# A change to a kernel

A Trainium2 kernel in raw Bass. Each change is traced through the code before it is run; then its result is given, and at the end why.

## The inputs

The reference program's inputs, by name, type and shape:

~~~text
x: float32 [32, 256, 128]
adj: float32 [32, 256, 256]
L0_gnn_w_se: float32 [3, 128]
L0_gnn_b_se: float32 [3]
L0_gnn_conv1_w: float32 [128, 128, 1]
L0_gnn_bn1_g: float32 [128]
L0_gnn_bn1_b: float32 [128]
L0_gnn_bn1_m: float32 [128]
L0_gnn_bn1_v: float32 [128]
L0_gnn_conv2_w: float32 [128, 128, 17]
L0_gnn_bn2_g: float32 [128]
L0_gnn_bn2_b: float32 [128]
L0_gnn_bn2_m: float32 [128]
L0_gnn_bn2_v: float32 [128]
L0_gnn_w_msg: float32 [128, 128]
L0_gnn_b_msg: float32 [128]
L0_gnn_w_ih: float32 [384, 256]
L0_gnn_b_ih: float32 [384]
L0_gnn_w_hh: float32 [384, 128]
L0_gnn_b_hh: float32 [384]
~~~

## The kernel

This version passes the check below. Parts that the changes do not touch are left out, as marked.

~~~python
from contextlib import ExitStack
import numpy as np
import concourse.bass as bass
from concourse import mybir
ALU = mybir.AluOpType
ACT = mybir.ActivationFunctionType
F32 = mybir.dt.float32
F32R = mybir.dt.float32r
P = 128
B = 32
N = 256
TAPS = 17
# ... lines 13 to 16 left out
C = GB * N
# ... lines 18 to 21 left out
CH = 512
NC = C // CH
MB = N // P
# ... lines 25 to 33 stand in the diff
PRODUCTS = [
    (H3, S0123, True), (D2, S02, True), (D3, S13, False),
    (E1, S01, True), (F0, 0, True), (F1, 1, False),
    (E3, S23, False), (F2, 2, False), (F3, 3, False),
# ... lines 38 to 40 left out
KAL, KCL, KAR, KCR, KNL, KNR, KNM = range(14, 21)
SEL, IDN = 21, 21 + P
NCST = 21 + 2 * P
ISD1, ISD2, SC1, SC2, SH1, SH2, TM1, TM2, BR, BZ, BH, BSE, BL, BRR, NSC2 = range(15)
# ... lines 45 to 50 stand in the diff
        def sb(name, shape, dt=F32):
            return ctx.enter_context(nc.sbuf_tensor(name, shape, dt))
        def sem(name):
            return ctx.enter_context(nc.semaphore(name))
        x = sb("x", [P, C])
        xs = sb("xs", [P, 2, CH])
        x_hi, x_lo = sb("x_hi", [P, C], F32R), sb("x_lo", [P, C], F32R)
# ... lines 58 to 64 stand in the diff
        w_hi, w_lo = sb("w_hi", [P, NW, P], F32R), sb("w_lo", [P, NW, P], F32R)
        z_hi, z_lo = sb("z_hi", [P, ZW], F32R), sb("z_lo", [P, ZW], F32R)
        last_tap = sb("last_tap", [P, 1, P])
        cst = sb("cst", [P, NCST])
        vec = sb("vec", [P, NVEC])
        selb = sb("selb", [3, P])
        bse = sb("bse", [3, 1])
        bmsg = sb("bmsg", [2, P])
        bmsg_r = sb("bmsg_r", [2, P], F32R)
        ones_r = sb("ones_r", [2, P], F32R)
        L, R = sb("L", [P, 2, N], F32R), sb("R", [P, 2, N], F32R)
        msg = sb("msg", [P, 2, MB, P])
        m_hi, m_lo = sb("m_hi", [P, C], F32R), sb("m_lo", [P, C], F32R)
        c_hi, c_lo = sb("c_hi", [P, C], F32R), sb("c_lo", [P, C], F32R)
        r, z, hn = sb("r", [P, 2, CH]), sb("z", [P, 2, CH]), sb("hn", [P, 2, CH])
        stats = sb("stats", [P, C // P, 6])
        mv = sb("mv", [P, C // P, 2])
        rstd = sb("rstd", [P, C // P])
# ... lines 83 to 109 stand in the diff
        u_done, sq_ready, usum_done = sem("u_done"), sem("sq_ready"), sem("usum_done")
        lrhi_ready, lr_ready = sem("lrhi_ready"), sem("lr_ready")
# ... lines 112 to 118 stand in the diff
        r_ready, hn_ready, z_ready, n_ready = sem("r_ready"), sem("hn_ready"), sem("z_ready"), sem("n_ready")
        gated_ready, narg_ready, diff_ready, f_ready = (
            sem("gated_ready"), sem("narg_ready"), sem("diff_ready"), sem("f_ready"))
        turn_done, y_ready = sem("turn_done"), sem("y_ready")
        stats_ready, mv_ready, rstd_ready, out_ready = (
            sem("stats_ready"), sem("mv_ready"), sem("rstd_ready"), sem("out_ready"))
        block = ctx.enter_context(nc.Block())
        def chunk(t, k):
# ... lines 127 to 140 stand in the diff
        def _(sp):
            def load_x(g, k):
                sp.dma_start(chunk(x, k), xt_d[g, :, k * CH:(k + 1) * CH]).then_inc(x_loaded[k], 16)
            def load_xs(g, k):
                sp.dma_start(xs[:, k % 2], xt_d[g, :, k * CH:(k + 1) * CH]).then_inc(xs_loaded[k % 2], 16)
            def load_xn(g, k):
                sp.dma_start(xn[:, NB * k:NB * k + NB, :],
                             xn_d[g, :, NB * k:NB * k + NB, :]).then_inc(xn_loaded[k], 16)
            def load_adj(g, pair):
                sp.dma_start(adj[:, pair % 2], adj_d[g, pair]).then_inc(adj_loaded[pair % 2], 16)
            def store(g, k):
                sp.wait_ge(out_ready, 4 * g + k + 1)
                sp.dma_start(out_d[g, :, NB * k:NB * k + NB, :],
                             xn[:, NB * k:NB * k + NB, :]).then_inc(out_stored[k], 16)
            def adj_rest(g):
# ... lines 156 to 176 stand in the diff
                load_xn(0, k)
            adj_rest(0)
            with sp.Fori(0, NG - 1) as g:
                for s in range(2):
                    sp.wait_ge(x_ready, 4 * g + s + 3)
                    load_xs(g + 1, s)
                    sp.wait_ge(a_ready, 8 * g + 2 * s + 6)
                    load_adj(g + 1, s)
                for k in range(NC):
                    if k < 2:
                        sp.wait_ge(x_ready, 4 * g + k + 5)
                        load_xs(g + 1, k + 2)
                    sp.wait_ge(diff_ready, 4 * g + k + 1)
# ... lines 190 to 193 left out
                for k in range(NC):
                    sp.wait_ge(out_stored[k], 16 * g + 16)
# ... lines 196 to 198 left out
            for k in range(NC):
                sp.wait_ge(out_stored[k], 16 * NG)
        @block.tensor
        def _(pe):
# ... lines 203 to 208 left out
            def conv1(g, k):
                pe.wait_ge(x_ready, 4 * g + k + 1)
                if k >= 2:
                    pe.wait_ge(h_ready, 4 * g + k - 1)
                three(conv1_bank[k % 2][:, :], w_hi[:, W1, :], w_lo[:, W1, :], chunk(x_hi, k), chunk(x_lo, k),
                      True, True).then_inc(conv1_done, 1)
            def u_rows(g, q):
                if q == 1:
                    pe.wait_ge(lrhi_ready, 2 * g + 1)
                pe.wait_ge(x_ready, 4 * g + 2 * q + 2)
                for i in range(4):
                    b = 4 * q + i
                    s = slice(96 - 32 * i, ZW - 32 * i)
                    last = three(u_bank[:, 0:N], z_hi[:, s], z_lo[:, s], x_hi[:, b * N:(b + 1) * N],
                                 x_lo[:, b * N:(b + 1) * N], i == 0, False)
                last.then_inc(u_done, 1)
# ... lines 225 to 227 left out
            def messages(g, b):
                if b >= 1:
                    pe.wait_ge(msg_ready, 8 * g + b)
                pe.wait_ge(x_ready, 4 * g + b // 2 + 1)
                rows = bmsg_r[:, :].rearrange("p (o d) -> p o d", o=1).broadcast_to([2, MB, P])
                mm(msg_bank[:, 0:MB * P], ones_r[:, :], rows, start=True)
                for mb in range(MB):
                    cols = msg_bank[:, mb * P:(mb + 1) * P]
                    mm(cols, nodes(x_hi, b, mb), w_hi[:, WMSG, :])
                    mm(cols, nodes(x_hi, b, mb), w_lo[:, WMSG, :])
                    last = mm(cols, nodes(x_lo, b, mb), w_hi[:, WMSG, :], stop=(mb == MB - 1))
                last.then_inc(msg_done, 1)
            def distances(g, b):
# ... lines 241 to 245 left out
                for mb in range(MB):
                    last = mm(dist_bank[b % 2][:, mb * N:(mb + 1) * N], L[rows, q, mb * P:(mb + 1) * P],
                              R[rows, q, :], start=True, stop=True)
                last.then_inc(dist_done, 1)
            def gather(g, b):
# ... lines 251 to 253 left out
                if b % 2 == 0:
                    if pair < 2:
                        pe.wait_ge(h_ready, 4 * g + pair + 3)
                    else:
                        pe.wait_ge(m_ready, 4 * g + pair - 1)
                for mb in range(MB):
                    last = mm(nmp_bank[pair % 2][:, (b % 2) * N:(b % 2 + 1) * N], msg[:, b % 2, mb, :],
                              A[:, b % 2, mb * N:(mb + 1) * N], start=(mb == 0), stop=(mb == MB - 1))
                last.then_inc(nmp_done, 1)
# ... lines 263 to 273 stand in the diff
                    else:
                        pe.wait_ge(prod_used, 6 * g + (n - 2) - (n - 2) // 3)
                for t in range(TG + extra):
                    w = 4 * t if t == TG else (4 * t + f if f < 4 else TAPS + TG * (f - 4) + t)
                    vh, vl = (V[:, slot, :].rearrange("p (b j) -> p b j", b=GB)[:, :, t:t + NI]
                              for V in (V_hi, V_lo))
                    last = three(conv2_bank[n % 2][:, :], cw_hi[:, w, :], cw_lo[:, w, :], vh, vl, t == 0,
                                 t == TG + extra - 1)
                last.then_inc(conv2_done, 1)
            def mix_stage(g, first):
# ... lines 284 to 289 stand in the diff
                    if n == 0:
                        u_rows(g, 1)
# ... lines 292 to 298 left out
            def gates(g, k):
                xk, mk, ck = ((chunk(a, k), chunk(b, k)) for a, b in ((x_hi, x_lo), (m_hi, m_lo), (c_hi, c_lo)))
                def part(out, w, v, start=False, stop=False):
                    return three(out[:, :], w_hi[:, w, :], w_lo[:, w, :], v[0], v[1], start, stop)
                if k >= 1:
                    pe.wait_ge(r_ready, 4 * g + k)
                part(r_bank, HHR, xk, start=True)
                if k >= 1:
                    pe.wait_ge(hn_ready, 4 * g + k)
# ... lines 308 to 310 left out
                part(z_bank, HHZ, xk, start=True).then_inc(gx_done, 1)
# ... lines 312 to 314 left out
                if k >= 1:
                    part(r_bank, ICR, ck, stop=True).then_inc(rhn_done, 1)
# ... lines 317 to 319 left out
                if k == 0:
                    pe.wait_ge(c_ready, 4 * g + 4)
                    part(r_bank, ICR, ck, stop=True).then_inc(rhn_done, 1)
                part(in_bank, ICN, ck, stop=True)
                part(z_bank, ICZ, ck, stop=True).then_inc(zin_done, 1)
            def turn(g, k):
                pe.wait_ge(f_ready, 4 * g + k + 1)
                if k >= 2:
                    pe.wait_ge(y_ready, 4 * g + k - 1)
                for j in range(NB):
                    last = nc.tensor.transpose(turn_bank[k % 2][:, j * P:(j + 1) * P],
                                               r[:, k % 2, j * P:(j + 1) * P], cst[:, IDN:IDN + P])
                last.then_inc(turn_done, 1)
            def gru_stage(g, last):
                for k in range(NC):
                    gates(g, k)
                    if k >= 1:
# ... lines 337 to 349 stand in the diff
            gru_stage(NG - 1, True)
        @block.scalar
        def _(act):
# ... lines 353 to 362 stand in the diff
                dst = H[:, :, :].rearrange("p c (b j) -> p b c j", b=GB)[:, 2 * k:2 * k + 2, :, JP:JP + NI]
                nc.scalar.activation(dst, src, ACT.Relu, bias=v(SH1), scale=v(SC1)).then_inc(h_ready, 1)
# ... lines 365 to 367 left out
            def operands(g, q):
                act.wait_ge(usum_done, 2 * g + q + 1)
                u = u_bank[:, 0:N]
                for dst in (VL[:, q, 0:N], L[:, q, :]):
                    nc.scalar.activation(dst, u, ACT.Identity, bias=v(BL), scale=cst[:, KAL:KAL + 1])
                for dst in (VR[:, q, 0:N], R[:, q, :]):
                    last = nc.scalar.activation(dst, u, ACT.Identity, bias=v(BRR), scale=cst[:, KAR:KAR + 1])
                last.then_inc(lrhi_ready, 1)
# ... lines 376 to 382 left out
                act.wait_ge(dist_done, 8 * g + b + 1)
                nc.scalar.activation(A[:, b % 2, :], dist_bank[b % 2][:, :], ACT.Exp).then_inc(exp_ready, 1)
# ... lines 385 to 399 stand in the diff
                                     bias=(v(SH2) if j == 0 else 0.0), scale=v(SC2)).then_inc(s_ready, 1)
            def relu2(g, c):
                act.wait_ge(t_ready, 4 * g + c + 1)
                nc.scalar.activation(phase(c_hi, c), inner(c), ACT.Relu).then_inc(chi_ready, 1)
            def mix_stage(g):
                squares(g, 0)
# ... lines 406 to 411 stand in the diff
                    if b == 1:
                        squares(g, 1)
# ... lines 414 to 416 left out
                    if b == 2:
                        operands(g, 1)
# ... lines 419 to 427 left out
            def gru_stage(g, last):
                for k in range(NC):
                    if not last:
                        split_x(g + 1, k, False)
                    act.wait_ge(rhn_done, 4 * g + k + 1)
# ... lines 433 to 438 stand in the diff
                    nc.scalar.activation(hn[:, k % 2, :], hn[:, k % 2, :], ACT.Tanh,
# ... lines 440 to 472 stand in the diff
                mix_stage(g + 1)
            gru_stage(NG - 1, True)
        @block.gpsimd
        def _(pool):
            def rsqrt(dst, src, eps, n):
                shape = [P, dst.shape[1]]
                nc.gpsimd.tensor_tensor(dst, src, eps.broadcast_to(shape), ALU.add).then_inc(eps_added, 1)
# ... lines 480 to 483 left out
            steps = [0]
            def step(dst, a, b, op):
                nc.gpsimd.tensor_tensor(dst, a, b, op).then_inc(pool_step, 1)
                steps[0] += 1
                pool.wait_ge(pool_step, steps[0])
# ... lines 489 to 491 left out
            pool.wait_ge(cst_loaded, 16)
# ... lines 493 to 500 left out
            nc.gpsimd.tensor_tensor(vec[:, BH:BH + 1], cst[:, BHN:BHN + 1], half_c, ALU.mult).then_inc(vec_ready, 1)
# ... lines 502 to 507 left out
        def _(dve):
            steps = [0]
            def step(ins):
                steps[0] += 1
                ins.then_inc(setup_step, 1)
                dve.wait_ge(setup_step, steps[0])
            def v(c):
                return vec[:, c:c + 1]
            def con(c, n=P):
                return cst[0:n, c:c + 1]
            TT, TS, STT = nc.vector.tensor_tensor, nc.vector.tensor_scalar, nc.vector.scalar_tensor_tensor
            def setup_small():
                rows = H[:, :, :].rearrange("p c (b j) -> p (c b) j", b=GB)
                nc.vector.memset(rows[:, :, 0:JP], 0.0)
                nc.vector.memset(rows[:, :, JP + NI:J], 0.0)
# ... lines 523 to 543 stand in the diff
                STT(v(BL), v(BSE), con(KAL), con(KCL), ALU.mult, ALU.add)
                step(STT(v(BRR), v(BSE), con(KAR), con(KCR), ALU.mult, ALU.add))
                step(TS(v(NSC2), v(SC2), -1.0, None, ALU.mult))
# ... lines 547 to 597 stand in the diff
                STT(R[:, q, :], f32(R[:, q, :]), con(KNR), VR[:, q, 0:N], ALU.mult, ALU.add).then_inc(lr_ready, 1)
            def mask(g, b):
                if b % 2 == 0:
                    dve.wait_ge(adj_loaded[b // 2 % 2], 32 * g + 16 * (b // 4) + 16)
                dve.wait_ge(exp_ready, 8 * g + b + 1)
                TT(A[:, b % 2, :], A[:, b % 2, :], adj[:, b // 2 % 2, b % 2].rearrange("p m n -> p (m n)"),
                   ALU.mult).then_inc(a_ready, 1)
            def sums_lo(g, pair):
                dve.wait_ge(mhi_ready, 4 * g + pair + 1)
                TT(chunk(m_lo, pair), nmp_bank[pair % 2][:, :], f32(chunk(m_hi, pair)),
                   ALU.subtract).then_inc(m_ready, 1)
            def product(g, j, side):
# ... lines 610 to 615 stand in the diff
            def conv_sum(g, c):
                j, side = 1 + c // 2, c % 2
                t, p1 = inner(c), grid(P1[:, side, :])
                dve.wait_ge(prod_used, 6 * g + 2 * j + side + 1)
                if c < 2:
                    TT(t, p1, t, ALU.add).then_inc(t_step, 1)
                    dve.wait_ge(t_step, 4 * g + 2 * c + 1)
                    TT(t, t, phase(x, c), ALU.add).then_inc(t_ready, 1)
                    TT(p1, p1, phase(x, c + 2), ALU.add).then_inc(t_step, 1)
                else:
                    dve.wait_ge(t_step, 4 * g + 2 * (c - 2) + 2)
                    TT(t, p1, t, ALU.subtract).then_inc(t_ready, 1)
            def conv_lo(g, c):
                dve.wait_ge(chi_ready, 4 * g + c + 1)
                STT(phase(c_lo, c), inner(c), 0.0, f32(phase(c_hi, c)), ALU.max, ALU.subtract).then_inc(c_ready, 1)
            def rows(k):
                return xn[:, NB * k:NB * k + NB, :]
            def residual(g, k):
                dve.wait_ge(turn_done, 4 * g + k + 1)
                dve.wait_ge(xn_loaded[k], 16 * g + 16)
                STT(rows(k), rows(k), 4.0, turn_bank[k % 2][:, :].rearrange("p (a d) -> p a d", a=NB), ALU.mult,
                    ALU.add).then_inc(y_ready, 1)
            def norm_stats(g, k):
                dve.wait_ge(y_ready, 4 * g + k + 1)
                for j in range(NB):
                    last = nc.vector.bn_stats(stats[:, NB * k + j, :], rows(k)[:, j, :])
                last.then_inc(stats_ready, 1)
            def norm_mean(k):
                for j in range(NB * k, NB * k + NB):
                    last = nc.vector.bn_aggr(mv[:, j, :], stats[:, j, :])
                last.then_inc(mv_ready, 1)
            def normalise(g, k):
                dve.wait_ge(rstd_ready, 4 * g + k + 1)
                for j in range(NB):
                    y, n = rows(k)[:, j, :], NB * k + j
                    last = TS(y, y, mv[:, n, 0:1], rstd[:, n:n + 1], ALU.subtract, ALU.mult)
                last.then_inc(out_ready, 1)
            def mix_stage(g, prev):
# ... lines 654 to 695 stand in the diff
            def gru_stage(g, last):
# ... lines 697 to 751 stand in the diff
                mix_stage(g + 1, g)
            gru_stage(NG - 1, True)
def constants():
    con = np.zeros((P, 7), np.float32)
# ... lines 756 to 769 left out
    con[1, KNM - KAL] = -1
    return con, sel, selb, np.eye(P, dtype=np.float32)
def kernel(**inputs):
# ... lines 773 to 775 left out
    x, adj = a["x"], a["adj"]
# ... lines 777 to 786 stand in the diff
    con, sel, selb, idn = constants()
    arrays = {
# ... lines 789 to 791 left out
        "wsm": np.concatenate(blocks, axis=1),
        "wcv": a["conv2_w"].transpose(1, 2, 0),
        "cst": np.concatenate([np.stack(par, axis=1), con, sel, idn], axis=1),
# ... lines 795 to 806 left out
~~~

## The check

Each version is built for the chip and then run in the instruction-level simulator with its race detector on. The run must end, and the outputs must be finite and agree with the reference within bounds. A version can fail by a data race, a semaphore race, a deadlock, NaN or inf, wrong values, a read of memory that it has not written, or a refusal by the build. The simulator fills memory that was never written with NaN and refuses most reads of bytes that still belong to an earlier tile.

## Change 1, to the kernel above

~~~diff
--- before.py
+++ after.py
@@ -25,9 +25,9 @@
 NB = CH // P
 TG = TAPS // 4
 SL = GB * J
-QS = SL // 2
+QS = SL // NC
 STACK = 20
-F0, F1, F2, F3, D2, D3, E1, E3, H3 = range(9)
+D2, D3, H3, F0, F1, F2, F3, E1, E3 = range(9)
 NS = 9
 S01, S02, S13, S23, S0123 = range(4, 9)
 NSUM = 5
@@ -45,6 +45,7 @@
 NVEC = 15
 W1, WMSG, HHR, HHZ, HHN, ICR, ICZ, ICN, IMR, IMZ, IMN = range(11)
 NW = 11
+SM = 3 + 2 * P
 ZW = 224
 def build(nc, xt_d, xn_d, adj_d, wsm_d, wcv_d, cst_d, bmsg_d, bse_d, selb_d, out_d):
     with ExitStack() as ctx:
@@ -58,7 +59,7 @@
         xn = sb("xn", [P, C // P, P])
         adj = sb("adj", [P, 2, 2, MB, N])
         H = sb("H", [P, PH, SL])
-        EF = sb("EF", [P, 10, QS])
+        EF = sb("EF", [P, 2, 10, QS])
         V_hi, V_lo = sb("V_hi", [P, NS, SL], F32R), sb("V_lo", [P, NS, SL], F32R)
         cw_hi = sb("cw_hi", [P, TAPS + NSUM * TG, P], F32R)
         cw_lo = sb("cw_lo", [P, TAPS + NSUM * TG, P], F32R)
@@ -83,27 +84,30 @@
         pconst = sb("pconst", [P, 4])
         A = r
         VL, VR = z, hn
-        ef = EF[:, :, :].rearrange("p a b -> p (a b)")
-        P1 = ef[:, 0:2 * CH].rearrange("p (c n) -> p c n", c=2)
-        S = ef[:, 2 * CH:4 * CH].rearrange("p (c n) -> p c n", c=2)
+        ef = EF[:, :, :, :].rearrange("p u a b -> p (u a b)")
+        S = ef[:, 0:2 * CH].rearrange("p (c n) -> p c n", c=2)
+        P1 = ef[:, 2 * CH:4 * CH].rearrange("p (c n) -> p c n", c=2)
         wraw = ef[:, 0:NW * P + 3]
         taps = xn
-        tapsum = x[:, :].rearrange("p (s g o) -> p s g o", s=4, g=TG)
+        tapsum = [x[:, i * CH:(i + 1) * CH].rearrange("p (g o) -> p g o", g=TG) for i in range(4)]
+        tapsum.append(z[:, 1, :].rearrange("p (g o) -> p g o", g=TG))
+        x_first = r
         bank = [ctx.enter_context(nc.psum_tensor(f"bank{i}", [P, CH], F32)) for i in range(8)]
         conv1_bank = nmp_bank = [bank[0], bank[1]]
         u_bank, dist_bank, msg_bank = bank[2], [bank[3], bank[4]], bank[5]
         r_bank, z_bank, in_bank, hn_bank = bank[2], bank[3], bank[4], bank[5]
         conv2_bank = turn_bank = [bank[6], bank[7]]
         x_loaded = [sem(f"x_loaded{k}") for k in range(NC)]
+        x_first_loaded = [sem(f"x_first_loaded{s}") for s in range(2)]
         xs_loaded = [sem(f"xs_loaded{s}") for s in range(2)]
         xn_loaded = [sem(f"xn_loaded{k}") for k in range(NC)]
         adj_loaded = [sem(f"adj_loaded{s}") for s in range(2)]
         out_stored = [sem(f"out_stored{k}") for k in range(NC)]
-        cst_loaded, small_loaded, bias_loaded, taps_loaded = (
-            sem("cst_loaded"), sem("small_loaded"), sem("bias_loaded"), sem("taps_loaded"))
+        cst_loaded, bias_loaded, taps_loaded = sem("cst_loaded"), sem("bias_loaded"), sem("taps_loaded")
+        small_loaded = [sem("small_loaded0"), sem("small_loaded1")]
         pconst_ready, eps_added, pool_step = sem("pconst_ready"), sem("eps_added"), sem("pool_step")
         vec_ready, bse_spread, setup_step = sem("vec_ready"), sem("bse_spread"), sem("setup_step")
-        whi_ready, small_ready = sem("whi_ready"), sem("small_ready")
+        whi_ready, small_ready, gatesw_ready = sem("whi_ready"), sem("small_ready"), sem("gatesw_ready")
         tapsum_ready, cwhi_ready, cw_ready = sem("tapsum_ready"), sem("cwhi_ready"), sem("cw_ready")
         xhi_ready, x_ready = sem("xhi_ready"), sem("x_ready")
         conv1_done, h_ready = sem("conv1_done"), sem("h_ready")
@@ -112,7 +116,8 @@
         msg_done, msg_ready = sem("msg_done"), sem("msg_ready")
         dist_done, exp_ready, a_ready = sem("dist_done"), sem("exp_ready"), sem("a_ready")
         nmp_done, mhi_ready, m_ready = sem("nmp_done"), sem("mhi_ready"), sem("m_ready")
-        e_ready, ef_ready, vhi_ready, v_ready = sem("e_ready"), sem("ef_ready"), sem("vhi_ready"), sem("v_ready")
+        d_ready, vahi_ready, va_ready = sem("d_ready"), sem("vahi_ready"), sem("va_ready")
+        e_ready, ef_ready, vbhi_ready, vb_ready = sem("e_ready"), sem("ef_ready"), sem("vbhi_ready"), sem("vb_ready")
         conv2_done, s_ready, prod_used = sem("conv2_done"), sem("s_ready"), sem("prod_used")
         t_step, t_ready, chi_ready, c_ready = sem("t_step"), sem("t_ready"), sem("chi_ready"), sem("c_ready")
         gx_done, rhn_done, zin_done = sem("gx_done"), sem("rhn_done"), sem("zin_done")
@@ -127,14 +132,16 @@
             return t[:, k * CH:(k + 1) * CH]
         def nodes(t, b, mb):
             return t[:, b * N + mb * P:b * N + (mb + 1) * P]
-        def half(t, s, q):
-            return t[:, s, q * QS:(q + 1) * QS]
+        def part(t, s, k):
+            return t[:, s, k * QS:(k + 1) * QS]
         def phase(t, c):
             return t[:, :].rearrange("p (b c i) -> p c b i", b=GB, c=PH)[:, c]
         def inner(c):
             return H[:, c, :].rearrange("p (b j) -> p b j", b=GB)[:, :, JP:JP + NI]
         def grid(t):
             return t.rearrange("p (b i) -> p b i", b=GB)
+        def odd_e(k):
+            return EF[:, k % 2, 0:4, :].rearrange("p (a two) j -> p a two j", two=2)[:, :, 1, :]
         def f32(ap):
             return ap.bitcast(F32)
         @block.sync
@@ -156,21 +163,21 @@
                 for pair in range(2, 4):
                     sp.wait_ge(a_ready, 8 * g + 2 * pair - 2)
                     load_adj(g, pair)
-            sp.dma_start(wraw, wsm_d[:, :]).then_inc(small_loaded, 16)
+            sp.dma_start(wraw[:, 0:SM], wsm_d[:, 0:SM]).then_inc(small_loaded[0], 16)
+            load_xs(0, 0)
             sp.dma_start(cst[:, :], cst_d[:, :]).then_inc(cst_loaded, 16)
-            load_xs(0, 0)
             load_xs(0, 1)
             sp.dma_start(bse[:, :], bse_d[:, :]).then_inc(bias_loaded, 16)
             sp.dma_start(selb[:, :], selb_d[:, :]).then_inc(bias_loaded, 16)
             sp.dma_start(bmsg[:, :], bmsg_d[:, :]).then_inc(bias_loaded, 16)
+            for k in (2, 3):
+                sp.dma_start(x_first[:, k - 2], xt_d[0, :, k * CH:(k + 1) * CH]).then_inc(x_first_loaded[k - 2], 16)
             sp.dma_start(taps[:, :, :], wcv_d[:, 0:TAPS - 1, :]).then_inc(taps_loaded, 16)
             sp.dma_start(last_tap[:, :, :], wcv_d[:, TAPS - 1:TAPS, :]).then_inc(taps_loaded, 16)
-            for k in range(2, NC):
-                sp.wait_ge(x_ready, k - 1)
-                load_xs(0, k)
             load_adj(0, 0)
+            sp.dma_start(wraw[:, SM:], wsm_d[:, SM:]).then_inc(small_loaded[1], 16)
             load_adj(0, 1)
-            sp.wait_ge(cw_ready, 1)
+            sp.wait_ge(cw_ready, 4)
             for k in range(NC):
                 load_x(0, k)
             for k in range(NC):
@@ -263,11 +270,13 @@
             def conv2(g, n, first):
                 slot, f, extra = PRODUCTS[n]
                 if n == 0:
-                    pe.wait_ge(v_ready, 2 * g + 2)
-                    if first:
-                        pe.wait_ge(cw_ready, 1)
-                    else:
-                        pe.wait_ge(y_ready, 4 * g)
+                    pe.wait_ge(va_ready, 4 * g + 4)
+                if n == 3:
+                    pe.wait_ge(vb_ready, 4 * g + 4)
+                if first and n < 4:
+                    pe.wait_ge(cw_ready, n + 1)
+                if not first and n < 2:
+                    pe.wait_ge(y_ready, 4 * g + n - 1)
                 if n >= 2:
                     if (n - 2) % 3 == 0:
                         pe.wait_ge(s_ready, 3 * g + (n - 2) // 3 + 1)
@@ -284,6 +293,8 @@
                 u_rows(g, 0)
                 messages(g, 0)
                 u_squares(g, 0)
+                if not first:
+                    turn(g - 1, NC - 1)
                 distances(g, 0)
                 for n in range(NP):
                     conv2(g, n, first)
@@ -337,13 +348,15 @@
                         turn(g, k - 1)
                     if not last:
                         conv1(g + 1, k)
-                turn(g, NC - 1)
+                if last:
+                    turn(g, NC - 1)
             pe.wait_ge(bias_loaded, 48)
             mm(bank[2][:, 0:1], selb[:, :], bse[:, :], start=True, stop=True).then_inc(bse_spread, 1)
             pe.wait_ge(small_ready, 1)
             for k in range(NC):
                 conv1(0, k)
             mix_stage(0, True)
+            pe.wait_ge(gatesw_ready, 1)
             with pe.Fori(0, NG - 1) as g:
                 gru_stage(g, False)
                 mix_stage(g + 1, False)
@@ -353,10 +366,15 @@
             def v(c):
                 return vec[:, c:c + 1]
             def split_x(g, k, first):
-                act.wait_ge(xs_loaded[k % 2], 32 * g + 16 * (k // 2) + 16)
+                if first and k >= 2:
+                    act.wait_ge(x_first_loaded[k - 2], 16)
+                    src = x_first[:, k - 2]
+                else:
+                    act.wait_ge(xs_loaded[k % 2], 32 * g + 16 * (k // 2) + (16 if first else 0))
+                    src = xs[:, k % 2]
                 if not first:
                     act.wait_ge(gx_done, 4 * g + k - 3)
-                nc.scalar.activation(chunk(x_hi, k), xs[:, k % 2, :], ACT.Copy).then_inc(xhi_ready, 1)
+                nc.scalar.activation(chunk(x_hi, k), src, ACT.Copy).then_inc(xhi_ready, 1)
             def relu1(g, k):
                 act.wait_ge(conv1_done, 4 * g + k + 1)
                 src = conv1_bank[k % 2][:, :].rearrange("p (b c i) -> p b c i", b=2, c=PH)
@@ -385,15 +403,20 @@
             def sums_hi(g, pair):
                 act.wait_ge(nmp_done, 8 * g + 2 * pair + 2)
                 nc.scalar.activation(chunk(m_hi, pair), nmp_bank[pair % 2][:, :], ACT.Copy).then_inc(mhi_ready, 1)
-            def transformed_hi(g, q):
-                act.wait_ge(ef_ready, 2 * g + q + 1)
-                nc.scalar.activation(V_hi[:, F0:D3 + 1, q * QS:(q + 1) * QS], EF[:, 4:10, :],
-                                     ACT.Copy).then_inc(vhi_ready, 1)
-                nc.scalar.activation(V_hi[:, E1:E3 + 1, q * QS:(q + 1) * QS],
-                                     EF[:, 0:4, :].rearrange("p (a two) j -> p a two j", two=2)[:, :, 1, :], ACT.Copy)
-                nc.scalar.activation(half(V_hi, H3, q), half(H, 3, q), ACT.Copy).then_inc(vhi_ready, 1)
+            def early_hi(g, k):
+                act.wait_ge(h_ready, 4 * g + k + 1)
+                nc.scalar.activation(part(V_hi, H3, k), part(H, 3, k), ACT.Copy)
+                act.wait_ge(d_ready, 4 * g + k + 1)
+                nc.scalar.activation(V_hi[:, D2:D3 + 1, k * QS:(k + 1) * QS], EF[:, k % 2, 8:10, :],
+                                     ACT.Copy).then_inc(vahi_ready, 1)
+            def late_hi(g, k):
+                act.wait_ge(ef_ready, 4 * g + k + 1)
+                nc.scalar.activation(V_hi[:, F0:F3 + 1, k * QS:(k + 1) * QS], EF[:, k % 2, 4:8, :], ACT.Copy)
+                nc.scalar.activation(V_hi[:, E1:E3 + 1, k * QS:(k + 1) * QS], odd_e(k), ACT.Copy).then_inc(vbhi_ready, 1)
             def shared(g, j):
                 act.wait_ge(conv2_done, NP * g + 3 * j + 1)
+                if j == 0:
+                    act.wait_ge(vb_ready, 4 * g + 3)
                 if j == 2:
                     act.wait_ge(prod_used, 6 * g + 2)
                 nc.scalar.activation(S[:, j % 2, :], conv2_bank[(3 * j) % 2][:, :], ACT.Identity,
@@ -406,6 +429,7 @@
                 message(g, 0)
                 operands(g, 0)
                 weights(g, 0)
+                late_hi(g, 3)
                 for b in range(1, GB + 1):
                     if b in (1, 4, 7):
                         shared(g, b // 3)
@@ -433,6 +457,8 @@
                     nc.scalar.activation(r[:, k % 2, :], r_bank[:, :], ACT.Tanh, bias=v(BR), scale=0.5).then_inc(r_ready, 1)
                     nc.scalar.activation(hn[:, k % 2, :], hn_bank[:, :], ACT.Identity, bias=v(BH),
                                          scale=0.5).then_inc(hn_ready, 1)
+                    if not last and k >= 1:
+                        late_hi(g + 1, k - 1)
                     act.wait_ge(zin_done, 4 * g + k + 1)
                     nc.scalar.activation(z[:, k % 2, :], z_bank[:, :], ACT.Tanh, bias=v(BZ), scale=0.5).then_inc(z_ready, 1)
                     act.wait_ge(narg_ready, 4 * g + k + 1)
@@ -440,33 +466,30 @@
                                          bias=cst[:, BIN:BIN + 1]).then_inc(n_ready, 1)
                     if not last:
                         relu1(g + 1, k)
-                        if k == 2:
-                            transformed_hi(g + 1, 0)
-                if not last:
-                    transformed_hi(g + 1, 1)
-            act.wait_ge(small_loaded, 16)
-            nc.scalar.activation(w_hi[:, 0:2, :], wraw[:, 0:2 * P].rearrange("p (a b) -> p a b", b=P),
+                        early_hi(g + 1, k)
+            act.wait_ge(small_loaded[0], 16)
+            nc.scalar.activation(w_hi[:, 0:2, :], wraw[:, 3:SM].rearrange("p (a b) -> p a b", b=P),
                                  ACT.Copy).then_inc(whi_ready, 1)
-            nc.scalar.activation(w_hi[:, 2:, :], wraw[:, 2 * P:NW * P].rearrange("p (a b) -> p a b", b=P),
-                                 ACT.Copy).then_inc(whi_ready, 1)
-            for k in range(2):
+            for k in range(NC):
                 split_x(0, k, True)
             act.wait_ge(vec_ready, 1)
             for k in range(NC):
-                if k >= 2:
-                    split_x(0, k, True)
-            for k in range(NC):
                 relu1(0, k)
-            transformed_hi(0, 0)
+            sums = cw_hi[:, TAPS:, :].rearrange("p (s g) o -> p s g o", g=TG)
             act.wait_ge(taps_loaded, 32)
-            nc.scalar.activation(cw_hi[:, 0:TAPS - 1, :], taps[:, :, :], ACT.Copy)
             nc.scalar.activation(cw_hi[:, TAPS - 1:TAPS, :], last_tap[:, :, :], ACT.Copy).then_inc(cwhi_ready, 1)
-            transformed_hi(0, 1)
-            sums = cw_hi[:, TAPS:, :].rearrange("p (s g) o -> p s g o", g=TG)
             act.wait_ge(tapsum_ready, 1)
-            nc.scalar.activation(sums[:, 0:4], tapsum, ACT.Copy).then_inc(cwhi_ready, 1)
-            act.wait_ge(tapsum_ready, 2)
-            nc.scalar.activation(sums[:, 4:5], tapsum[:, 1:2], ACT.Copy).then_inc(cwhi_ready, 1)
+            nc.scalar.activation(sums[:, 4], tapsum[4], ACT.Copy).then_inc(cwhi_ready, 1)
+            act.wait_ge(small_loaded[1], 16)
+            nc.scalar.activation(w_hi[:, 2:, :], wraw[:, SM:].rearrange("p (a b) -> p a b", b=P),
+                                 ACT.Copy).then_inc(whi_ready, 1)
+            for k in range(NC):
+                early_hi(0, k)
+            for s in (1, 2, 0, 3):
+                nc.scalar.activation(sums[:, s], tapsum[s], ACT.Copy).then_inc(cwhi_ready, 1)
+            nc.scalar.activation(cw_hi[:, 0:TAPS - 1, :], taps[:, :, :], ACT.Copy).then_inc(cwhi_ready, 1)
+            for k in range(NC - 1):
+                late_hi(0, k)
             mix_stage(0)
             with act.Fori(0, NG - 1) as g:
                 gru_stage(g, False)
@@ -523,21 +546,18 @@
                 nc.vector.memset(f32(z_hi[:, :]), 0.0)
                 nc.vector.memset(f32(ones_r[:, :]), 1.0)
                 step(nc.vector.memset(f32(z_lo[:, :]), 0.0))
-                dve.wait_ge(small_loaded, 16)
-                ws = wraw[:, NW * P:NW * P + 3].rearrange("p (o s) -> p o s", o=1).broadcast_to([P, 4, 3])
+                dve.wait_ge(small_loaded[0], 16)
+                ws = wraw[:, 0:3].rearrange("p (o s) -> p o s", o=1).broadcast_to([P, 4, 3])
                 zh, zl = (t[:, 96:116].rearrange("p (q s) -> p q s", q=4)[:, :, 0:3] for t in (z_hi, z_lo))
                 step(nc.vector.tensor_copy(zh, ws))
                 TT(zl, ws, f32(zh), ALU.subtract)
-                for n, (a, b) in enumerate(((0, 2), (2, NW))):
-                    dve.wait_ge(whi_ready, n + 1)
-                    last = TT(w_lo[:, a:b, :], wraw[:, a * P:b * P].rearrange("p (a b) -> p a b", b=P),
-                              f32(w_hi[:, a:b, :]), ALU.subtract)
-                    if n == 0:
-                        dve.wait_ge(bias_loaded, 48)
-                        dve.wait_ge(cst_loaded, 16)
-                        step(nc.vector.tensor_copy(bmsg_r[:, :], bmsg[:, :]))
-                        STT(bmsg_r[:, :], f32(bmsg_r[:, :]), con(KNM, 2), bmsg[:, :], ALU.mult, ALU.add)
-                last.then_inc(small_ready, 1)
+                dve.wait_ge(bias_loaded, 48)
+                dve.wait_ge(cst_loaded, 16)
+                step(nc.vector.tensor_copy(bmsg_r[:, :], bmsg[:, :]))
+                STT(bmsg_r[:, :], f32(bmsg_r[:, :]), con(KNM, 2), bmsg[:, :], ALU.mult, ALU.add)
+                dve.wait_ge(whi_ready, 1)
+                TT(w_lo[:, 0:2, :], wraw[:, 3:SM].rearrange("p (a b) -> p a b", b=P), f32(w_hi[:, 0:2, :]),
+                   ALU.subtract).then_inc(small_ready, 1)
                 dve.wait_ge(bse_spread, 1)
                 step(nc.vector.tensor_copy(v(BSE), bank[2][:, 0:1]))
                 dve.wait_ge(vec_ready, 1)
@@ -547,51 +567,55 @@
             def setup_sums():
                 dve.wait_ge(taps_loaded, 32)
                 t = taps[:, :, :].rearrange("p (g k) o -> p g k o", k=4)
-                for s, a, b in ((S01, 0, 1), (S02, 0, 2), (S13, 1, 3), (S23, 2, 3)):
-                    last = TT(tapsum[:, s - 4], t[:, :, a, :], t[:, :, b, :], ALU.add)
-                last.then_inc(tapsum_ready, 1)
-            def setup_taps_lo():
-                dve.wait_ge(cwhi_ready, 1)
-                TT(cw_lo[:, 0:TAPS - 1, :], taps[:, :, :], f32(cw_hi[:, 0:TAPS - 1, :]), ALU.subtract)
-                TT(cw_lo[:, TAPS - 1:TAPS, :], last_tap[:, :, :], f32(cw_hi[:, TAPS - 1:TAPS, :]), ALU.subtract)
-            def setup_sums_lo():
-                lo, hi = (c[:, TAPS:, :].rearrange("p (s g) o -> p s g o", g=TG) for c in (cw_lo, cw_hi))
-                dve.wait_ge(cwhi_ready, 2)
-                TT(lo[:, 0:4], tapsum, f32(hi[:, 0:4]), ALU.subtract).then_inc(setup_step, 1)
-                steps[0] += 1
-                dve.wait_ge(setup_step, steps[0])
-                TT(tapsum[:, 1], tapsum[:, 0], tapsum[:, 3], ALU.add).then_inc(tapsum_ready, 1)
-                dve.wait_ge(cwhi_ready, 3)
-                TT(lo[:, 4], tapsum[:, 1], f32(hi[:, 4]), ALU.subtract).then_inc(cw_ready, 1)
-            def split_x(g, k):
+                for s, a, b in ((S01, 0, 1), (S23, 2, 3), (S02, 0, 2), (S13, 1, 3)):
+                    last = TT(tapsum[s - 4], t[:, :, a, :], t[:, :, b, :], ALU.add)
+                step(last)
+                TT(tapsum[4], tapsum[0], tapsum[3], ALU.add).then_inc(tapsum_ready, 1)
+            def setup_gates_lo():
+                dve.wait_ge(whi_ready, 2)
+                TT(w_lo[:, 2:, :], wraw[:, SM:].rearrange("p (a b) -> p a b", b=P), f32(w_hi[:, 2:, :]),
+                   ALU.subtract).then_inc(gatesw_ready, 1)
+            lo_sums, hi_sums = (c[:, TAPS:, :].rearrange("p (s g) o -> p s g o", g=TG) for c in (cw_lo, cw_hi))
+            def setup_sum_lo(s, n):
+                dve.wait_ge(cwhi_ready, n)
+                return TT(lo_sums[:, s], tapsum[s], f32(hi_sums[:, s]), ALU.subtract)
+            def setup_taps_lo(a, b, n):
+                dve.wait_ge(cwhi_ready, n)
+                src = taps[:, a:b, :] if b < TAPS else last_tap[:, :, :]
+                return TT(cw_lo[:, a:b, :], src, f32(cw_hi[:, a:b, :]), ALU.subtract)
+            def split_x(g, k, first):
                 dve.wait_ge(xhi_ready, 4 * g + k + 1)
-                TT(chunk(x_lo, k), xs[:, k % 2, :], f32(chunk(x_hi, k)), ALU.subtract).then_inc(x_ready, 1)
+                src = x_first[:, k - 2] if first and k >= 2 else xs[:, k % 2]
+                TT(chunk(x_lo, k), src, f32(chunk(x_hi, k)), ALU.subtract).then_inc(x_ready, 1)
             def shifted(a, n, q):
                 flat = H[:, :, :].rearrange("p a b -> p (a b)")
                 at = a * SL + q * QS + 1
                 return flat[:, at:at + n * SL].rearrange("p (a b) -> p a b", a=n)[:, :, 0:QS]
-            def differences_e(g, q):
-                dve.wait_ge(h_ready, 4 * g + 2 * q + 2)
-                if q == 1:
-                    dve.wait_ge(vhi_ready, 4 * g + 2)
-                    dve.wait_ge(v_ready, 2 * g + 1)
-                cols = slice(q * QS, (q + 1) * QS)
-                TT(EF[:, 0:2, :], H[:, 0:2, cols], H[:, 2:4, cols], ALU.subtract)
-                TT(EF[:, 2:4, :], H[:, 2:4, cols], shifted(0, 2, q), ALU.subtract).then_inc(e_ready, 1)
-            def differences_f(g, q):
-                TT(EF[:, 8, :], half(H, 2, q), half(H, 3, q), ALU.subtract)
-                TT(EF[:, 9, :], half(H, 3, q), shifted(0, 1, q)[:, 0], ALU.subtract)
-                dve.wait_ge(e_ready, 2 * g + q + 1)
-                TT(EF[:, 4:7, :], EF[:, 0:3, :], EF[:, 1:4, :], ALU.subtract)
-                TT(EF[:, 7, :], EF[:, 3, :], ef[:, 1:QS + 1], ALU.subtract).then_inc(ef_ready, 1)
-            def transformed_lo(g, q):
-                cols = slice(q * QS, (q + 1) * QS)
-                dve.wait_ge(vhi_ready, 4 * g + 2 * q + 1)
-                TT(V_lo[:, F0:D3 + 1, cols], EF[:, 4:10, :], f32(V_hi[:, F0:D3 + 1, cols]), ALU.subtract)
-                dve.wait_ge(vhi_ready, 4 * g + 2 * q + 2)
-                TT(V_lo[:, E1:E3 + 1, cols], EF[:, 0:4, :].rearrange("p (a two) j -> p a two j", two=2)[:, :, 1, :],
-                   f32(V_hi[:, E1:E3 + 1, cols]), ALU.subtract)
-                TT(half(V_lo, H3, q), half(H, 3, q), f32(half(V_hi, H3, q)), ALU.subtract).then_inc(v_ready, 1)
+            def early_differences(g, k):
+                dve.wait_ge(h_ready, 4 * g + k + 1)
+                TT(EF[:, k % 2, 8, :], part(H, 2, k), part(H, 3, k), ALU.subtract)
+                TT(EF[:, k % 2, 9, :], part(H, 3, k), shifted(0, 1, k)[:, 0], ALU.subtract).then_inc(d_ready, 1)
+            def early_lo(g, k):
+                cols = slice(k * QS, (k + 1) * QS)
+                dve.wait_ge(vahi_ready, 4 * g + k + 1)
+                TT(part(V_lo, H3, k), part(H, 3, k), f32(part(V_hi, H3, k)), ALU.subtract)
+                TT(V_lo[:, D2:D3 + 1, cols], EF[:, k % 2, 8:10, :], f32(V_hi[:, D2:D3 + 1, cols]),
+                   ALU.subtract).then_inc(va_ready, 1)
+            def late_differences_e(g, k):
+                cols = slice(k * QS, (k + 1) * QS)
+                TT(EF[:, k % 2, 0:2, :], H[:, 0:2, cols], H[:, 2:4, cols], ALU.subtract)
+                TT(EF[:, k % 2, 2:4, :], H[:, 2:4, cols], shifted(0, 2, k), ALU.subtract).then_inc(e_ready, 1)
+            def late_differences_f(g, k):
+                dve.wait_ge(e_ready, 4 * g + k + 1)
+                first_e = EF[:, k % 2, :, :].rearrange("p a b -> p (a b)")[:, 1:QS + 1]
+                TT(EF[:, k % 2, 7, :], EF[:, k % 2, 3, :], first_e, ALU.subtract)
+                TT(EF[:, k % 2, 4:7, :], EF[:, k % 2, 0:3, :], EF[:, k % 2, 1:4, :], ALU.subtract).then_inc(ef_ready, 1)
+            def late_lo(g, k):
+                cols = slice(k * QS, (k + 1) * QS)
+                dve.wait_ge(vbhi_ready, 4 * g + k + 1)
+                TT(V_lo[:, F0:F3 + 1, cols], EF[:, k % 2, 4:8, :], f32(V_hi[:, F0:F3 + 1, cols]), ALU.subtract)
+                TT(V_lo[:, E1:E3 + 1, cols], odd_e(k), f32(V_hi[:, E1:E3 + 1, cols]),
+                   ALU.subtract).then_inc(vb_ready, 1)
             def operands(g, q):
                 dve.wait_ge(lrhi_ready, 2 * g + q + 1)
                 STT(L[:, q, :], f32(L[:, q, :]), con(KNL), VL[:, q, 0:N], ALU.mult, ALU.add)
@@ -610,6 +634,8 @@
                 n = 3 * j + 1 + side
                 dve.wait_ge(s_ready, 3 * g + j + 1)
                 dve.wait_ge(conv2_done, NP * g + n + 1)
+                if j == 0 and side == 0:
+                    dve.wait_ge(vb_ready, 4 * g + 4)
                 dst = grid(P1[:, side, :]) if j == 0 else inner(2 * (j - 1) + side)
                 STT(dst, grid(conv2_bank[n % 2][:, :]), v(NSC2 if side else SC2), grid(S[:, j % 2, :]), ALU.mult,
                     ALU.add).then_inc(prod_used, 1)
@@ -654,42 +680,68 @@
                 def norm(what, *args):
                     if prev is not None:
                         what(*args)
+                def stats_done(k):
+                    norm(lambda: dve.wait_ge(stats_ready, 4 * prev + k + 1))
+                norm(residual, prev, NC - 1)
                 operands(g, 0)
-                for k in range(NC):
-                    norm(norm_stats, prev, k)
-                norm(lambda: dve.wait_ge(stats_ready, 4 * prev + 4))
+                if prev is not None:
+                    late_differences_e(g, 3)
+                    late_differences_f(g, 3)
                 mask(g, 0)
-                for k in range(NC):
-                    norm(norm_mean, k)
+                if prev is None:
+                    setup_sum_lo(1, 3).then_inc(cw_ready, 1)
+                    setup_sum_lo(2, 4).then_inc(cw_ready, 1)
+                    late_differences_e(g, 3)
+                    late_differences_f(g, 3)
+                else:
+                    late_lo(g, 3)
+                norm(norm_stats, prev, 0)
+                stats_done(0)
+                mask(g, 1)
+                norm(norm_mean, 0)
+                if prev is None:
+                    late_lo(g, 3)
+                    setup_sum_lo(0, 5)
+                    setup_sum_lo(3, 6)
                 product(g, 0, 0)
-                mask(g, 1)
+                norm(norm_stats, prev, 1)
+                stats_done(1)
+                mask(g, 2)
+                norm(norm_mean, 1)
+                operands(g, 1)
+                if prev is None:
+                    setup_taps_lo(0, TAPS - 1, 7).then_inc(cw_ready, 1)
                 norm(normalise, prev, 0)
-                operands(g, 1)
                 product(g, 0, 1)
-                mask(g, 2)
+                norm(norm_stats, prev, 2)
+                stats_done(2)
+                mask(g, 3)
+                norm(norm_mean, 2)
+                sums_lo(g, 0)
                 norm(normalise, prev, 1)
-                mask(g, 3)
-                sums_lo(g, 0)
+                norm(norm_stats, prev, 3)
+                stats_done(3)
+                mask(g, 4)
+                norm(norm_mean, 3)
                 norm(normalise, prev, 2)
-                mask(g, 4)
-                product(g, 1, 0)
                 for k in range(NC):
                     dve.wait_ge(x_loaded[k], 16 * g + 16)
+                product(g, 1, 0)
+                mask(g, 5)
                 conv_sum(g, 0)
                 sums_lo(g, 1)
                 norm(normalise, prev, 3)
-                mask(g, 5)
                 product(g, 1, 1)
+                mask(g, 6)
                 conv_sum(g, 1)
                 conv_lo(g, 0)
-                mask(g, 6)
+                mask(g, 7)
                 sums_lo(g, 2)
                 conv_lo(g, 1)
-                mask(g, 7)
                 product(g, 2, 0)
                 conv_sum(g, 2)
+                conv_lo(g, 2)
                 sums_lo(g, 3)
-                conv_lo(g, 2)
                 product(g, 2, 1)
                 conv_sum(g, 3)
                 conv_lo(g, 3)
@@ -697,55 +749,58 @@
                 for k in range(NC):
                     rk, zk, hk = r[:, k % 2, :], z[:, k % 2, :], hn[:, k % 2, :]
                     if not last:
-                        split_x(g + 1, k)
-                        if k == 2:
-                            differences_e(g + 1, 0)
-                            differences_f(g + 1, 0)
-                        if k == 3:
-                            transformed_lo(g + 1, 0)
+                        split_x(g + 1, k, False)
                     dve.wait_ge(r_ready, 4 * g + k + 1)
                     dve.wait_ge(hn_ready, 4 * g + k + 1)
                     STT(hk, rk, 1.0, hk, ALU.add, ALU.mult).then_inc(gated_ready, 1)
+                    if not last and k >= 1:
+                        late_lo(g + 1, k - 1)
                     dve.wait_ge(gated_ready, 4 * g + k + 1)
                     dve.wait_ge(zin_done, 4 * g + k + 1)
                     TT(hk, hk, in_bank[:, :], ALU.add).then_inc(narg_ready, 1)
                     if k >= 1:
                         residual(g, k - 1)
-                        if last:
-                            norm_stats(g, k - 1)
-                            dve.wait_ge(stats_ready, 4 * g + k)
                     dve.wait_ge(n_ready, 4 * g + k + 1)
                     TT(rk, chunk(x, k), hk, ALU.subtract).then_inc(diff_ready, 1)
-                    if last and k >= 1:
-                        norm_mean(k - 1)
                     dve.wait_ge(diff_ready, 4 * g + k + 1)
                     dve.wait_ge(z_ready, 4 * g + k + 1)
                     STT(rk, zk, -1.0, rk, ALU.add, ALU.mult).then_inc(f_ready, 1)
                     if last and k >= 1:
-                        normalise(g, k - 1)
+                        norm_stats(g, k - 1)
+                        dve.wait_ge(stats_ready, 4 * g + k)
+                        norm_mean(k - 1)
+                        if k < NC - 1:
+                            normalise(g, k - 1)
+                    if not last:
+                        early_differences(g + 1, k)
+                        if k < NC - 1:
+                            late_differences_e(g + 1, k)
+                            late_differences_f(g + 1, k)
+                        early_lo(g + 1, k)
                 if last:
                     residual(g, NC - 1)
                     norm_stats(g, NC - 1)
                     dve.wait_ge(stats_ready, 4 * g + NC)
                     norm_mean(NC - 1)
+                    normalise(g, NC - 2)
                     normalise(g, NC - 1)
-                else:
-                    differences_e(g + 1, 1)
-                    differences_f(g + 1, 1)
-                    residual(g, NC - 1)
-                    transformed_lo(g + 1, 1)
             setup_small()
             for k in range(NC):
-                split_x(0, k)
-            differences_e(0, 0)
-            differences_f(0, 0)
+                split_x(0, k, True)
             setup_sums()
-            transformed_lo(0, 0)
-            differences_e(0, 1)
-            differences_f(0, 1)
-            setup_taps_lo()
-            transformed_lo(0, 1)
-            setup_sums_lo()
+            setup_gates_lo()
+            dve.wait_ge(gatesw_ready, 1)
+            for k in range(NC):
+                early_differences(0, k)
+                early_lo(0, k)
+                if k == 0:
+                    setup_taps_lo(TAPS - 1, TAPS, 1)
+                if k == 1:
+                    setup_sum_lo(4, 2).then_inc(cw_ready, 1)
+            for k in range(NC - 1):
+                late_differences_e(0, k)
+                late_differences_f(0, k)
+                late_lo(0, k)
             mix_stage(0, None)
             with dve.Fori(0, NG - 1) as g:
                 gru_stage(g, False)
@@ -777,10 +832,10 @@
     xp = x.reshape(B, NI, PH, P).transpose(0, 2, 1, 3).reshape(B, N, P)
     ap = adj.reshape(B, NI, PH, NI, PH).transpose(0, 2, 1, 4, 3).reshape(B, N, N)
     w_ih, w_hh = a["w_ih"], a["w_hh"]
-    blocks = ([a["conv1_w"][:, :, 0].T, a["w_msg"].T] +
+    blocks = ([a["w_se"].T, a["conv1_w"][:, :, 0].T, a["w_msg"].T] +
               [w_hh[i * P:(i + 1) * P].T for i in range(3)] +
               [w_ih[i * P:(i + 1) * P, :P].T for i in range(3)] +
-              [w_ih[i * P:(i + 1) * P, P:].T for i in range(3)] + [a["w_se"].T])
+              [w_ih[i * P:(i + 1) * P, P:].T for i in range(3)])
     b_ih, b_hh = a["b_ih"].reshape(3, P), a["b_hh"].reshape(3, P)
     par = [a[f"bn{i}_{what}"] for what in "gbmv" for i in (1, 2)]
     par += [b_ih[0], b_ih[1], b_hh[0], b_hh[1], b_hh[2], b_ih[2]]
~~~

### Trace

1. Hunks in order.
 - `QS = SL // NC`, V slot numbers permuted, `SM = 3 + 2 * P`, and EF becomes two buffers of ten rows.
 - `S`/`P1` swap places in `ef`. `tapsum` becomes a list over x and `z[:, 1]`, and `x_first` lies in r.
 - Semaphores: split `small_loaded`, `x_first_loaded`, `gatesw_ready`, `d_ready`, `vahi_ready`, `va_ready`, `vbhi_ready`, `vb_ready`.
 - Sync: new load order, and x and xn loads wait for `cw_ready` 4.
 - PE: conv2 waits on `va_ready`, `vb_ready`, `cw_ready` and split `y_ready`. `turn(g, NC - 1)` leaves the gru stage and goes behind `u_squares` of the next mix stage.
 - ACT: `early_hi`/`late_hi` per chunk, new setup order, a `vb_ready` wait in `shared`.
 - DVE: differences and low parts per chunk, new order of masks, norms and setup.
 - Host: `w_se` moves to the front of the weights.

2. Host layout against reads. `w_se` fills columns 0:3, conv1 and message weights 3:259, and SM = 259. The nine gate matrices follow. `wraw[:, 3:SM]` and `wraw[:, SM:]` match both DMAs, and `ws = wraw[:, 0:3]` matches.

3. EF halves. One buffer is 10·QS words, so wraw (1411), S (0 to 1024) and P1 (1024 to 2048) all need checking against it. J is on an unprinted line; 68 (64 plus four taps) would give QS = 136 and halves at 0 and 1360. Does `shared(g, 0)` overwrite live E or F rows of buffer 0? It waits `vb_ready, 4 * g + 3`, so `late_lo(g, 2)`, the last user of buffer 0, is done. S ends at 1024, below 1360. P1 crosses into buffer 1, which chunk 3 uses; `product` for j = 0, side 0 waits `vb_ready, 4 * g + 4`. Both are ordered.

4. Reuse of EF at trip k + 2. `late_differences_e(g+1, 2)` overwrites buffer 0 rows 0:4. ACT's `late_hi(0)`, which waits for `ef_ready` behind DVE's own reads of them in `late_differences_f`, read rows 1 and 3 and raised `vbhi_ready`, which `late_lo(0)` at trip 1 waits for. Rows 8 and 9 have the same cover through `vahi_ready`. `first_e` takes its last element from row 1, so only the last column of F3 is affected. F3 has no extra tap; with J = 68 its reads stop at column 66 of each batch, and the odd column is unused.

5. Could V be overwritten while conv2 of group g reads it? `early_hi(g+1, k)` waits for `h_ready`, which follows `conv1_done`. That conv1 lies behind all of conv2(g) on PE, and matmuls complete in program order. V is covered.

6. Setup. wraw is read by ACT (`whi_ready` 2) and by `setup_gates_lo`, and DVE then waits `gatesw_ready` before `early_differences(0, 0)` writes EF. The order of cw increments is sum 4 with the last tap (1), S02 (2), S13 (3), then S01, S23 and the taps (4). Products 0, 1, 2 and 3 need 1, 2, 3 and 4, which agrees. `load_x` and `load_xn` overwrite tapsum and taps only after `cw_ready` 4, and that increment's wait for `cwhi_ready` 7 covers ACT's reads. `x_first` in r is read before `x_ready` 4. Where `distances` fall between products is on unprinted lines, so the first-group interleaving is not fully decidable.

7. The moved `turn`. Which waits went with it? Before, PE ended each gru stage with `turn(g, NC - 1)`, hence `pe.wait_ge(f_ready, 4 * g + k + 1)` = 4g+4. The DVE instruction that raises f_ready for k = 3 follows its wait for `r_ready` 4g+4 and `hn_ready` 4g+4. So PE knew that ACT had finished reading `r_bank` and `hn_bank` of chunk 3.

8. Now PE runs, at k = 3 of group g: `gates(g, 3)`, `turn(g, 2)`, `conv1(g + 1, 3)`, then mix stage g+1 with `u_rows(g + 1, 0)`, `messages(g + 1, 0)`, `u_squares(g + 1, 0)`, and only then `turn(g, 3)`. `u_bank` is bank[2], the same as `r_bank`; `msg_bank` is bank[5], the same as `hn_bank`.

9. Does any remaining wait cover ACT's `activation(r[:, k % 2, :], r_bank[:, :], ...)` for k = 3, which raises r_ready to 4g+4? With g = 0 the candidates are these.
 - `gates(0, 3)` waits r_ready 3 and hn_ready 3, both of chunk 2.
 - Its unprinted lines cannot hold the cover before `rhn_done`, since ACT reads only after that. Three lines after it, ahead of the ICN product, are unseen; the printed pattern waits on the previous chunk.
 - `turn(0, 2)` waits f_ready 3 and y_ready 1.
 - `conv1(1, 3)` waits x_ready 8 and h_ready 6. `split_x(1, 3)` stands before the r read on ACT, and on DVE before `dve.wait_ge(r_ready, 4)`. h_ready 6 is `relu1(1, 1)`, at trip 1.
 - `u_rows(1, 0)` has q = 0, so it skips `lrhi_ready` and waits only x_ready 6.
 None of these requires r_ready 4.

10. Bank 5 follows the same path. `messages(1, 0)` has b = 0, skips `msg_ready` and waits x_ready 5. ACT's Identity out of `hn_bank` for chunk 3 raises hn_ready to 4, which PE has not waited for. Its `start=True` matmul can therefore write bank[5] during that read.

11. Could DVE or ACT hold PE back indirectly? `u_squares(1, 0)` does depend on ACT's later work, but it comes after the bank 2 and bank 5 writes. The distances in banks 3 and 4 come after the moved turn and stay covered. The Trainium skill's PSUM page says the hardware does not arbitrate: a PE write with a ScalarE read on one bank and quadrant raises `PSUM_COLLISION`. PE's work between `rhn_done` and u_rows only makes overlap less likely and does not order it.

12. Turn banks. `turn(g-1, 3)` writes bank[7]; conv2 n = 0 (bank 6) waits y_ready 4g−1 and n = 1 (bank 7) waits 4g, with `residual(prev, 3)` first in DVE's mix stage. PE reaches that turn with no wait on the residual, so there is no cycle.

13. Weighing. The EF, V, weight and turn-bank changes are closed by waits. The exposed place is the lost f_ready 4g+4 wait ahead of `u_rows` and `messages`, met first as the first looped gru stage passes into the second mix stage. Values would probably still be right in simulated timing, so a detector of unordered accesses should report first. The residual doubt is three unseen lines in `gates` and the unseen product interleaving. The forecast is a data race on bank[2], with bank[5] beside it.

Verdict before the run: it fails with a data race (chance of passing: 13 in 100).

### Result

The version failed with a data race.

~~~text
PsumBankConflict: PSUM bank conflict (core 0): PE WRITE(bank2) and the earlier Activation READ(bank2) both use PSUM bank 2, partitions 0-31, and nothing orders them: the earlier instruction is Activation instruction #100 and engine PE is only synchronized with Activation instructions through #99.
Prior Instruction I-1450 : ACT Activation wait:S[rhn_done]>=R[Activation_tmp_1447] out=[dt.float32@r_set+512:[[1024, 128], [1, 512]]] in=[dt.float32@bank2_set:[[512, 128], [1, 512]], dt.float32@vec_set+8:[[15, 128], [1, 1]], 0.5, 0] func=ActivationFunctionType.Tanh  update:S[r_ready]++1
Current Instruction I-727 :  PE Matmult wait:S[x_ready]>=R[PE_tmp_629] out=[dt.float32@bank2_set:[[512, 128], [1, 256]]] in=[dt.float32r@x_hi_set:[[2048, 128], [1, 256]], dt.float32r@z_hi_set+96:[[224, 128], [1, 128]]] start_tensor_calc=True stop_tensor_calc=False tile_size=(128, 128) tile_position=(0, 0) 
~~~

## Trying a fix

Steps 7 to 10 found this: PE's Matmult I-727 is `u_rows` writing bank2 behind x_ready alone; Activation's Tanh I-1450, instruction #100 against #99 known, reads it. Bank 5 has the same slip. PE needs r_ready and hn_ready; waiting f_ready there would undo the move.

~~~diff
--- before.py
+++ after.py
@@ -291,5 +291,9 @@
                 last.then_inc(conv2_done, 1)
             def mix_stage(g, first):
+                if not first:
+                    pe.wait_ge(r_ready, 4 * g)
                 u_rows(g, 0)
+                if not first:
+                    pe.wait_ge(hn_ready, 4 * g)
                 messages(g, 0)
                 u_squares(g, 0)
~~~

For mix stage g, 4g counts all four chunks of every earlier group, so both reads precede the writes to banks 2 and 5. ACT's last gates need only products PE has already issued, so no cycle arises; the next increments follow later PE products. Banks 3 and 4 stay behind the moved turn's f_ready. What remains is unprinted: where `squares` writes, and how distances fall between first-group products. Both look likely to hold. Chance of passing: 80 in 100.

The patched version passed the check.

The run confirms that with the two waits the bank 2 conflict is gone and that no other fault appears in this check; the patched version was not run on a chip. They cure the fault and keep the moved `turn`. `u_rows` now waits for ACT's last `r_bank` read, and `messages` for its last `hn_bank` read. The `hn_ready` wait was not tested alone. Where `squares` writes and how distances fall between first-group products were guesses at left-out lines.

## Why change 1 failed

The rule comes from the message and the Trainium skill's PSUM page: two engines' accesses to one bank and quadrant need ordering; where they overlap in time, the chip raises `PSUM_COLLISION` and colliding reads mostly return wrong data. Before the change, `turn(g, NC - 1)` stood ahead of `u_rows` and `messages`, so its `f_ready` wait protected both banks. On a chip the result can be wrong when the accesses overlap, and also when the write lands before the read; how often was not measured.

The trace in hindsight. The forecast was right. Step 9 decided it by listing PE's waits up to `u_rows(1, 0)` and finding none that needs `r_ready` 4; steps 7 and 8 supplied the lost `f_ready` wait and the shared bank. Step 1 is too broad about the moved block: the last group keeps its `turn(g, NC - 1)` in the gru stage. Step 3 guessed J = 68, and step 4's column numbers rest on it. Step 9 leaned on three left-out lines of `gates`, and the result settles that they hold no covering wait for bank 2. Step 11's dependence of `u_squares` on ACT also rests on left-out lines. The first-group interleaving that step 6 left open is settled for this checker by the patched version, which keeps it. Step 10's second fault, bank 5, was not reported in the run; the patched version orders it by its `hn_ready` wait.

To carry over. When a block is moved later on an engine, list every access that its wait covered indirectly, and check each access that now precedes it against the last conflicting access by each engine, to the same PSUM bank under all of the bank's names or to the same SBUF bytes.
